# A change to a kernel

A Trainium2 kernel in Tile for eight cores. Each change is traced through the code before it is run; then its result is given, and at the end why.

## The inputs

From the reference program:

~~~python
kernel_name = 'mk_vit_tower_cls_d1_tok_img256_0c0ded'
~~~

The reference program's inputs, by name, type and shape, before any split over the cores:

~~~text
x: bfloat16 [16, 256, 56, 56]
cls_tok: bfloat16 [1, 1, 256]
L0_tok_w1: bfloat16 [768, 256]
L0_tok_b1: bfloat16 [768]
L0_tok_w2: bfloat16 [256, 256]
L0_tok_b2: bfloat16 [256]
L0_tok_pos_emb: bfloat16 [7, 7]
L0_attn_t: bfloat16 [4]
L0_attn_w_qkv: bfloat16 [256, 384]
L0_attn_mem_kv: bfloat16 [2, 4, 32, 4]
L0_attn_w_out: bfloat16 [128, 256]
L0_attn_b_out: bfloat16 [256]
L0_attn_g_out: bfloat16 [256]
L0_attn_g_pre: bfloat16 [256]
L0_ffn_attention_mask: bfloat16 [8, 1, 1, 4096]
L0_ffn_wr: bfloat16 [256, 1]
L0_ffn_br: bfloat16 [1]
L0_ffn_w1: bfloat16 [256, 1024]
L0_ffn_b1: bfloat16 [1024]
L0_ffn_w2: bfloat16 [1024, 256]
L0_ffn_b2: bfloat16 [256]
~~~

## The kernel

This version passes the check below. Parts that the changes do not touch are left out, as marked.

~~~python
import math
from contextlib import ExitStack
import ml_dtypes
import numpy as np
import concourse.bass as bass
import concourse.tile as tile
from concourse import mybir
from concourse.libnrt import (
    PhysicalAddress,
    get_dma_mask_from_physical,
    logical_to_physical_core_id,
)
BF = mybir.dt.bfloat16
F32 = mybir.dt.float32
I32 = mybir.dt.int32
AF = mybir.ActivationFunctionType
ALU = mybir.AluOpType
AX = mybir.AxisListType
ET = mybir.EngineType
NIMG = 2
NT = 25
NTOK = 3136
SEQ = 3137
KSEL = 1567
LAST = 65
SCORE = 1.0 / math.sqrt(32.0)
GROUPS = [(0, 6), (6, 12), (12, 18), (18, 25)]
SHIPS = [
    [(0, 8), (8, 16), (16, 21), (21, 25)],
    [(0, 4), (4, 8), (8, 12), (12, 16), (16, 20), (20, 23), (23, 25)],
]
def input_shard_spec():
    return {"x": (("core_a", "core_b", "hbm"), None, None, None)}
COUNTS = {}
def _bf(a):
    return np.ascontiguousarray(a.astype(ml_dtypes.bfloat16))
def _rows(t):
    return 128 if t < NT - 1 else LAST
def _np_consts():
    pack = np.zeros((128, 4, 128))
    pack[:, 0] = np.eye(128)
    for h in range(4):
        pack[h * 32 : h * 32 + 32, 1, h * 32 : h * 32 + 32] = 1
    pack[0, 2, :] = 1
    pack[0, 3, :64] = 1
    pack[1, 3, 64] = 1
    z = np.zeros((128, NT, 64))
    for t in range(NT):
# ... lines 49 to 69 left out
    io = np.tile(np.arange(1, 16, dtype=np.float32)[None], (128, 1))
    return _bf(pack), _bf(z), _bf(oh), io
def _segments(t0, n):
    w, out = t0, []
    while w < t0 + n:
        i, j = divmod(w, 14)
        m = min(t0 + n - w, 14 - j)
        out.append((w - t0, i, j, m))
        w += m
    return out
def kernel(tc, ins, outs):
    nc = tc.nc
    out = outs[0]
    dve, act, pool_e, pe, sp = nc.vector, nc.scalar, nc.gpsimd, nc.tensor, nc.sync
    pack_d, z_d, oh_d, io_d = [
        nc.inline_tensor(a, name=f"cst{i}") for i, a in enumerate(_np_consts())
    ]
    with ExitStack() as st:
        cp = st.enter_context(tc.tile_pool(name="const", bufs=1))
        wk = st.enter_context(tc.tile_pool(name="work", bufs=1))
        sm = st.enter_context(tc.tile_pool(name="small", bufs=2))
        ps = st.enter_context(
            tc.tile_pool(name="ps", bufs=6, space=bass.MemoryType.PSUM)
        )
        pacc = st.enter_context(
            tc.tile_pool(name="pacc", bufs=2, space=bass.MemoryType.PSUM)
        )
        dr = st.enter_context(
            tc.tile_pool(name="dr", bufs=1, space=bass.MemoryType.DRAM)
        )
        def psum(shape, dt=F32):
            return ps.tile(shape, dt, name="ps", tag="ps")
        def acc(shape):
            return pacc.tile(shape, F32, name="pacc", tag="pacc")
        x = ins["x"]
        def big(shape, name, tag, dt=BF, bufs=1):
            return wk.tile(shape, dt, name=name, tag=tag, bufs=bufs)
        def load_x(b):
            t = big([128, 2, 57 * 56], "xr", "s5")
            for kc in range(2):
                src = x[b, kc * 128 : kc * 128 + 128].rearrange("p r c -> p (r c)")
                eng = sp if kc == 0 else act
                eng.dma_start(out=t[:, kc, 0 : 54 * 56], in_=src[:, 112 : 56 * 56])
                eng.dma_start(out=t[:, kc, 54 * 56 : 56 * 56], in_=src[:, 0:112])
            return t
        pack = cp.tile([128, 4, 128], BF, name="pack")
        sp.dma_start(out=pack[:], in_=pack_d[:, :, :])
        w1n = big([128, 6, 256], "w1n", "s8")
        sp.dma_start(out=w1n[:], in_=ins["L0_tok_w1"].rearrange("(n p) c -> p n c", p=128))
        row1 = big([1, 768 + 256 * 3 + 1024], "row1", "s7")
        act.dma_start(
            out=row1[:, 0:768], in_=ins["L0_tok_b1"].rearrange("(o f) -> o f", o=1)
        )
        xr0 = load_x(0)
        act.dma_start(
            out=row1[:, 768:1024], in_=ins["L0_tok_b2"].rearrange("(o f) -> o f", o=1)
        )
# ... lines 127 to 138 left out
        pos = cp.tile([49, 1], BF, name="pos")
# ... lines 140 to 142 left out
        maskE = cp.tile([128, NT, 64], BF, name="maskE")
        maskL = cp.tile([128, NT, 64], BF, name="maskL")
        sp.dma_start(out=maskE[:], in_=z_d[:, :, :])
        w2n = cp.tile([128, 2, 256], BF, name="w2n")
        sp.dma_start(out=w2n[:], in_=ins["L0_tok_w2"].rearrange("(k p) c -> p k c", p=128))
        wq = cp.tile([128, 2, 384], BF, name="wq")
# ... lines 149 to 151 left out
        mem = cp.tile([128, 2, 4], BF, name="mem")
# ... lines 153 to 155 left out
        wo = cp.tile([128, 256], BF, name="wo")
        sp.dma_start(out=wo[:], in_=ins["L0_attn_w_out"][:, :])
        def bcast(src, n, name):
            t = cp.tile([128, n], BF, name=name)
            sp.dma_start(out=t[:], in_=src[:].partition_broadcast(128))
            return t
# ... lines 162 to 166 left out
        fw1 = cp.tile([128, 2, 1024], BF, name="fw1")
        sp.dma_start(out=fw1[:], in_=ins["L0_ffn_w1"].rearrange("(k p) c -> p k c", p=128))
        fw2 = cp.tile([128, 8, 256], BF, name="fw2")
        sp.dma_start(out=fw2[:], in_=ins["L0_ffn_w2"].rearrange("(k p) c -> p k c", p=128))
        io15 = cp.tile([128, 15], F32, name="io15")
        sp.dma_start(out=io15[:], in_=io_d[:, :])
        ident = pack[:, 0]
        bd = pack[:, 1]
        ones = cp.tile([128, 128], BF, name="ones")
        dve.memset(ones[:], 1.0)
        w1T = cp.tile([128, 2, 3, 8, 32], BF, name="w1T")
# ... lines 178 to 192 left out
        b1f = cp.tile([128, 6], F32, name="b1f")
        p = psum([128, 6])
        b1r = cp.tile([1, 3, 8, 32], BF, name="b1r")
        b1v = row1[:, 0:768].rearrange("o (e h t) -> o t h e", e=32, h=8, t=3)
# ... lines 197 to 199 left out
        for t in range(3):
            for g in range(2):
                pe.matmul(
                    p[:, t * 2 + g : t * 2 + g + 1],
                    lhsT=b1rf[:, (t * 2 + g) * 128 : (t * 2 + g) * 128 + 128],
                    rhs=ones[0:1, 0:1],
                    start=True,
                    stop=True,
                )
        dve.tensor_copy(b1f[:], p[:])
        class Img:
            pass
        imgs = []
        for b in range(NIMG):
            im = Img()
            im.b = b
            imgs.append(im)
        imgs[0].xr = xr0
        def g_qkv(im):
            xr_t = im.xr
            xq = xr_t[:].rearrange("p k (r c) -> p k r c", c=56)
            tmp = sm.tile([128, 2, 56, 2], BF, name="xtmp", tag="xtmp", bufs=1)
# ... lines 222 to 226 left out
            )
            im.q = big([128, 2, NTOK], "q", "s1" if im.b == 0 else "s7")
            im.k = big([128, 2, NTOK], "k", "s2" if im.b == 0 else "s8")
            im.V = big([128, NT, 8, 33], "V", "s3" if im.b == 0 else "s9")
# ... lines 231 to 240 left out
            for n in range(7):
# ... lines 242 to 261 left out
                ):
                    tt = [t for t in (tv, tv + 1) if t < NT]
                    p = psum([128, 2, 256])
                    for ti, t in enumerate(tt):
                        n_t = 128 if t < NT - 1 else 64
                        for kc in range(2):
                            pe.matmul(
                                p[:n_t, ti],
                                lhsT=xw[:, kc, t * 128 : t * 128 + n_t],
                                rhs=w1f[:, kc, 512:768],
                                start=kc == 0,
                                stop=kc == 1,
                            )
                    n_p = 128 if len(tt) == 2 else 64
                    src = p[:n_p, : len(tt)].rearrange("p t (h e) -> p t h e", h=8)
                    dst = im.V[:n_p, tt[0] : tt[-1] + 1, :, 0:32]
                    if (tv // 2) % 2 == 0:
                        dve.tensor_copy(dst, src)
                    else:
                        act.copy(dst, src)
                    tv += 2
                    yield
        def g_attn(im):
            im.aT = big([128, 2, NT * 128], "attnT", "s4" if im.b == 0 else "s6")
            pool_e.memset(im.aT[:, :, NTOK:], 0.0)
            im.rec = sm.tile([128, 26, 8], F32, name="rec", tag="rec")
            pool_e.memset(im.rec[:], 1.0)
            Es = {}
            def scores(qd, hh):
                tiles = list(range(qd * 4, min(NT, qd * 4 + 4)))
                nt = len(tiles)
                n = 128 if nt == 4 else 64
                banks = [psum([128, 4, 2, 64]) for _ in range(2)]
                add = im.b == 1
                for hx in range(2):
                    if add:
                        pe.matmul(
                            banks[hx][:n, :nt],
                            lhsT=ident[:n, :n],
                            rhs=maskL[:n, tiles[0] : tiles[0] + nt, :]
                            .unsqueeze(2)
                            .to_broadcast([n, nt, 2, 64]),
                            start=True,
                            stop=False,
                        )
                for ti, t in enumerate(tiles):
                    for g in range(2):
                        for grp in range(n // 64):
                            ts = slice(t * 128 + grp * 64, t * 128 + grp * 64 + 64)
                            for hx in range(2):
                                hl = hh * 2 + hx
                                hp = slice(hl * 32, hl * 32 + 32)
                                pe.matmul(
                                    banks[hx][grp * 64 : grp * 64 + 64, ti, g, :],
                                    lhsT=im.k[hp, g, ts],
                                    rhs=im.q[hp, g, ts],
                                    start=not add,
                                    stop=not add or (ti == nt - 1 and g == 1),
                                    tile_position=(hl * 32, grp * 64),
                                )
                if hh == 0:
                    Es[qd] = sm.tile([128, 4, 4, 2, 64], BF, name="E", tag="E")
                E = Es[qd]
                for hx in range(2):
                    hl = hh * 2 + hx
                    act.activation(
                        E[:n, hl, :nt], banks[hx][:n, :nt], AF.Exp, scale=SCORE
                    )
                    if not add:
                        (pool_e if hl >= 2 else dve).tensor_tensor(
                            E[:n, hl, :nt],
                            E[:n, hl, :nt],
                            maskE[:n, tiles[0] : tiles[0] + nt, :]
                            .unsqueeze(2)
                            .to_broadcast([n, nt, 2, 64]),
                            ALU.mult,
                        )
            def values(qd, pl):
                pr = qd * 2 + pl
                tiles = [t for t in (pr * 2, pr * 2 + 1) if t < NT]
                E = Es[qd]
# ... lines 343 to 359 left out
                for grp in range(ng):
                    rec = im.rec[:n, pr * 2 + grp, :]
                    dve.reciprocal(rec, av[grp][:n, :, 32])
                    at = sm.tile([128, 8, 32], BF, name="at", tag="at", bufs=4)
# ... lines 364 to 370 left out
                def finish():
                    transposes(pr, ats, n, len(tiles))
# ... lines 373 to 415 left out
            yield
        cst = Img()
        def g_consts1():
            pps = psum([128, 16])
            for q in range(16):
                pe.matmul(
                    pps[:, q : q + 1], lhsT=oh[:, q, :], rhs=pos[:], start=True, stop=True
                )
            eb = cp.tile([128, 2, 16], BF, name="eb")
            act.activation(eb[:, 0], pps[:], AF.Exp)
            dve.tensor_scalar(eb[:, 1], pps[:], math.sqrt(32.0), None, ALU.mult)
            zn = big([128, NT, 64], "zn", "s8")
            pool_e.tensor_scalar(zn[:], maskE[:], 3.0e4, -3.0e4, ALU.mult, ALU.add)
            for x, m in ((1, maskL), (0, maskE)):
                for w4 in range(4):
                    s = slice(w4 * 16, w4 * 16 + 16)
                    dve.tensor_tensor(
                        m[:, :, s],
                        maskE[:, :, s],
                        eb[:, x].unsqueeze(1).to_broadcast([128, NT, 16]),
                        ALU.mult,
                    )
            dve.tensor_tensor(maskL[:], maskL[:], zn[:], ALU.add)
        def rsqrt(dst, srcv, n):
            i = sm.tile([128, n], I32, name="rs_i", tag=f"rsi{n}")
            y = sm.tile([128, n], F32, name="rs_y", tag=f"rsy{n}")
            t = sm.tile([128, n], F32, name="rs_t", tag=f"rst{n}")
            dve.tensor_scalar(i[:], srcv.bitcast(I32), 1, None, ALU.arith_shift_right)
            dve.tensor_scalar(
                y[:].bitcast(I32), i[:], -1.0, float(0x5F3759DF), ALU.mult, ALU.add
            )
            for it in range(2):
# ... lines 448 to 451 left out
        def dot(dst, a, bvec):
            jk = sm.tile([128, 256], F32, name="djk", tag="djk", bufs=1)
            dve.tensor_tensor_reduce(
                jk[:], a, bvec, 1.0, 0.0, ALU.mult, ALU.add, dst
            )
        def square(on_dve, dst, src):
            if on_dve:
                dot(dst, src, src)
            else:
                jk = sm.tile([128, 256], BF, name="ajk", tag="ajk")
                act.activation(jk[:], src, AF.Square, accum_out=dst)
        def hilo(dst, src):
            n = src.shape[-1]
            dve.tensor_copy(dst[..., 0:n], src)
            dve.tensor_tensor(dst[..., n : 2 * n], src, dst[..., 0:n], ALU.subtract)
        def g_consts2():
            w2T = cst.w2T = cp.tile([128, 2, 256], BF, name="w2T")
# ... lines 469 to 475 left out
            ext = sm.tile([128, 2, 2], F32, name="ext", tag="ext")
            cst.w2e = cp.tile([128, 2, 4], BF, name="w2e")
# ... lines 478 to 490 left out
            cols = cp.tile([128, 14], F32, name="cols")
            dve.tensor_copy(cols[:], p[:])
            cst.fb1 = cols[:, 6:14]
            b1b = cp.tile([128, 2], BF, name="b1b")
            dve.tensor_copy(b1b[:], b1f[:, 4:6])
            bc = cp.tile([128, 2, 2], BF, name="bc")
# ... lines 497 to 509 left out
            brep = cp.tile([128, 2, 128], BF, name="brep")
            dve.tensor_copy(brep[:], bc[:, :, 0:1].to_broadcast([128, 2, 128]))
            cst.bias_h = bias_h = cp.tile([128, 256], BF, name="bias_h")
# ... lines 513 to 522 left out
            cst.bias_l = bias_l = cp.tile([128, 256], BF, name="bias_l")
# ... lines 524 to 528 left out
            cst.bext = bext = cp.tile([128, NT, 2], F32, name="bext")
            be = sm.tile([128, 2], F32, name="be", tag="be")
# ... lines 531 to 536 left out
            gw = cp.tile([128, 2, 384], BF, name="gw")
# ... lines 538 to 542 left out
            wc = cp.tile([128, 2, 384], BF, name="wc")
# ... lines 544 to 547 left out
            cst.wf = wf = cp.tile([128, 2, 384], BF, name="wf")
# ... lines 549 to 559 left out
            cst.brow = brow = cp.tile([128, 384], BF, name="brow")
# ... lines 561 to 580 left out
            cst.mke = cp.tile([4, 128], BF, name="mke")
            act.activation(cst.mke[:], p[0:4, 0, :], AF.Exp)
            cst.memv = cp.tile([4, 129], BF, name="memv")
            dve.tensor_copy(cst.memv[:, 0:128], p[0:4, 1, :])
            dve.memset(cst.memv[:, 128:129], 1.0)
            cst.bo4 = cp.tile([128, 256], F32, name="bo4")
            dve.tensor_scalar(cst.bo4[:], bo[:], 0.25, None, ALU.mult)
            cst.g16 = cp.tile([128, 256], F32, name="g16")
            dve.tensor_scalar(cst.g16[:], go[:], 16.0, None, ALU.mult)
            cst.brf = cp.tile([128, 1], F32, name="brf")
            dve.tensor_copy(cst.brf[:], brb[:])
            cst.swr = cp.tile([128, 1], F32, name="swr")
            dve.tensor_reduce(cst.swr[:], wr[:], AX.X, ALU.add)
            wr2 = cp.tile([128, 1], F32, name="wr2")
            dot(wr2[:], wr[:], wr[:])
            dve.tensor_scalar(wr2[:], wr2[:], 1e-30, None, ALU.max)
            nrm = cp.tile([128, 1], F32, name="nrm")
            rsqrt(nrm[:], wr2[:], 1)
            bnd = cst.bnd = cp.tile([128, 4], F32, name="bnd")
            dve.tensor_tensor(bnd[:, 0:1], nrm[:], wr2[:], ALU.mult)
            dve.tensor_scalar(bnd[:, 1:2], cst.brf[:], -1.0, None, ALU.mult)
            dve.tensor_tensor(bnd[:, 1:2], bnd[:, 1:2], cst.brf[:], ALU.max)
            dve.scalar_tensor_tensor(
                bnd[:, 2:3], bnd[:, 0:1], 16.5, bnd[:, 1:2], ALU.mult, ALU.add
            )
            dve.tensor_scalar(bnd[:, 0:1], bnd[:, 2:3], -1.001, None, ALU.mult)
            dve.tensor_scalar(bnd[:, 1:2], bnd[:, 2:3], 2.0 * 1.001 / 16.0, None, ALU.mult)
            yield
        def f32s(im, name, n=NT):
            t = sm.tile([128, n], F32, name=name, tag=name)
            setattr(im, name, t)
            return t
        def g_post1(im):
            im.h0 = big([128, NT, 256], "h0", "s1" if im.b == 0 else "s7")
            im.qke = big([128, NT, 256], "qke", "s2" if im.b == 0 else "s8")
            vq = big([128, NT * 129 + NT * 128], "vq", "s3" if im.b == 0 else "s9")
            im.v2 = vq[:, 0 : NT * 129].rearrange("p (t c) -> p t c", c=129)
            im.qT = vq[:, NT * 129 :]
            pool_e.memset(im.v2[:, :, 128:129], 1.0)
            ss, ms, hw, sr, c1, c2 = [
                f32s(im, n) for n in ("ss1", "ms", "hw", "sr", "c1", "c2")
            ]
            im.qs = sm.tile([128, NT, 4], F32, name="qs", tag="qs")
            pext = acc([128, NT, 4])
            w2T, wf = cst.w2T, cst.wf
            def proj(t0, t1):
                for ta in range(t0, t1, 2):
                    tt = list(range(ta, min(t1, ta + 2)))
                    p = psum([128, 2, 256])
                    for ti, t in enumerate(tt):
                        for k in range(2):
                            lhsT = im.aT[:, k, t * 128 : t * 128 + 128]
                            pe.matmul(
                                p[:, ti], lhsT=lhsT, rhs=w2T[:, k, :],
                                start=k == 0, stop=k == 1,
                            )
                        for k in range(2):
                            lhsT = im.aT[:, k, t * 128 : t * 128 + 128]
                            pe.matmul(
                                pext[:, t], lhsT=lhsT, rhs=cst.w2e[:, k, :],
                                start=k == 0, stop=k == 1,
                            )
                    bsrc = cst.bias_l if ta == NT - 1 else cst.bias_h
                    dve.tensor_tensor(
                        im.h0[:, ta : ta + len(tt)],
                        p[:, : len(tt)],
                        bsrc[:].unsqueeze(1).to_broadcast([128, len(tt), 256]),
                        ALU.add,
                    )
                    for t in tt:
                        square(im.b, ss[:, t : t + 1], im.h0[:, t])
                    yield
            def stats(t0, t1):
                G = t1 - t0
                g = slice(t0, t1)
                et = sm.tile([128, G, 4], F32, name="et", tag=f"et{G}")
# ... lines 657 to 661 left out
                vv = sm.tile([128, 2, G], F32, name="vv", tag=f"vv{G}")
                rr = sm.tile([128, 2, G], F32, name="rr", tag=f"rr{G}")
                msq = sm.tile([128, G], F32, name="msq", tag=f"msq{G}")
# ... lines 665 to 667 left out
                )
                dve.tensor_scalar(msq[:], msq[:], 0.0, None, ALU.max)
                dve.tensor_scalar(vv[:, 0], msq[:], 1e-5, None, ALU.add)
                dve.scalar_tensor_tensor(
                    vv[:, 1], vv[:, 0], 1e-24 / 256.0, msq[:], ALU.mult, ALU.max
                )
                rsqrt(
# ... lines 675 to 677 left out
                )
                dve.tensor_copy(sr[:, g], rr[:, 1])
                dve.tensor_scalar(c1[:, g], rr[:, 0], 1.0, None, ALU.add)
                dve.scalar_tensor_tensor(
                    c2[:, g], ms[:, g], -1.0, rr[:, 0], ALU.mult, ALU.mult
                )
                yield
            def qkv2(t0, t1):
                G = t1 - t0
                g = slice(t0, t1)
                for t in range(t0, t1):
                    pool_e.tensor_scalar(
                        im.h0[:, t], im.h0[:, t], c1[:, t : t + 1], c2[:, t : t + 1],
                        ALU.mult, ALU.add,
                    )
                    p = psum([128, 384])
                    for k in range(2):
                        pe.matmul(
                            p[:],
                            lhsT=im.aT[:, k, t * 128 : t * 128 + 128],
                            rhs=wf[:, k, :],
                            start=k == 0,
                            stop=False,
                        )
                    pe.matmul(
                        p[:],
                        lhsT=pack[:, 2 if t < NT - 1 else 3],
                        rhs=cst.brow[:],
                        start=False,
                        stop=True,
                    )
                    act.activation(
                        im.qke[:, t], p[:, 0:256], AF.Exp, scale=sr[:, t : t + 1]
                    )
                    if t % 2 or im.b:
                        dve.tensor_scalar(
                            im.v2[:, t, 0:128], p[:, 256:384], sr[:, t : t + 1], None,
                            ALU.mult,
                        )
                    else:
                        act.activation(
                            im.v2[:, t, 0:128], p[:, 256:384], AF.Copy,
                            scale=sr[:, t : t + 1],
                        )
                qv = im.qke[:, g, 0:128].rearrange("p t (h d) -> p t h d", h=4)
                dve.tensor_reduce(im.qs[:, g], qv, AX.X, ALU.add)
                dve.reciprocal(im.qs[:, g], im.qs[:, g])
                pool_e.tensor_tensor(
                    qv,
                    qv,
                    im.qs[:, g].unsqueeze(3).to_broadcast([128, G, 4, 32]),
                    ALU.mult,
                )
                yield
            def ctx(t0, t1):
                for t in range(t0, t1):
                    n = _rows(t)
                    pe.matmul(
                        pc[0][:], lhsT=im.qke[:n, t, 128:256], rhs=im.v2[:n, t],
                        start=t == 0, stop=False,
                    )
                yield
                p = psum([128, 8, 128], BF)
                for t in range(t0, t1):
                    pe.transpose(p[:, t - t0, :], im.qke[:, t, 0:128], ident)
                act.copy(
                    im.qT[:, t0 * 128 : t1 * 128],
                    p[:, : t1 - t0].rearrange("p a b -> p (a b)"),
                )
                yield
            pc = []
            G0, G1, G2, G3 = GROUPS
            for f, gr in (
                (proj, G0), (stats, G0), (proj, G1), (stats, G1), (qkv2, G0),
                (proj, G2), (stats, G2), (qkv2, G1), (None, 0), (ctx, G0),
                (proj, G3), (stats, G3), (qkv2, G2), (ctx, G1), (qkv2, G3),
                (ctx, G2), (ctx, G3),
            ):
                if f is None:
                    pc.append(acc([128, 129]))
                else:
                    yield from f(*gr)
            pc = pc[0]
            pe.matmul(pc[:], lhsT=cst.mke[:], rhs=cst.memv[:], start=False, stop=True)
            kr = im.kr = sm.tile([128, 1], F32, name="kr", tag="kr")
            dve.reciprocal(kr[:], pc[:, 128:129])
            dve.tensor_scalar(kr[:], kr[:], 32.0 ** -0.5, None, ALU.mult)
            cx = sm.tile([128, 128], BF, name="cx", tag="cx")
            dve.scalar_tensor_tensor(
                cx[:], pc[:, 0:128], kr[:], bd, ALU.mult, ALU.mult
            )
            p = psum([128, 128], BF)
            pe.transpose(p[:], cx[:], ident)
            cxT = sm.tile([128, 128], BF, name="cxT", tag="cxT")
            dve.tensor_copy(cxT[:], p[:])
            pm = psum([128, 256])
            pe.matmul(pm[:], lhsT=cxT[:], rhs=wo[:], start=True, stop=True)
            M = im.M = sm.tile([128, 2, 256], BF, name="M", tag="M")
            dve.tensor_tensor(M[:, 0], pm[:], cst.bo4[:], ALU.add)
            dve.tensor_tensor(M[:, 1], M[:, 0], cst.g16[:], ALU.mult)
            me = sm.tile([128, 2], F32, name="me", tag="me")
            im.me = sm.tile([128, 4], BF, name="me4", tag="me4")
            dve.tensor_reduce(me[:, 0:1], M[:, 1], AX.X, ALU.add)
            dot(me[:, 1:2], M[:, 1], wr[:])
            hilo(im.me, me[:])
            yield
        def g_post2(im):
            im.h1 = big([128, NT, 256], "h1", "s5" if im.b == 0 else "s1")
            im.a2 = big([128, NT, 256], "a2", "s4" if im.b == 0 else "s2")
            h1, a2 = im.h1, im.a2
            ssy, ry, ss2, m2, r2, r2p, m2r, wt = [
# ... lines 789 to 791 left out
            def pass1(t0, t1):
                for ta in range(t0, t1, 2):
                    tt = list(range(ta, min(t1, ta + 2)))
                    p = psum([128, 2, 256])
                    for ti, t in enumerate(tt):
                        qTt = im.qT[:, t * 128 : t * 128 + 128]
                        pe.matmul(p[:, ti], lhsT=qTt, rhs=im.M[:, 0], start=True, stop=True)
                        pe.matmul(pext[:, t], lhsT=qTt, rhs=im.me[:], start=True, stop=True)
                    for ti, t in enumerate(tt):
                        jk = sm.tile([128, 256], BF, name="ajk", tag="ajk")
# ... lines 802 to 809 left out
            def pass2(t0, t1):
# ... lines 811 to 824 left out
                G = t1 - t0
                et = sm.tile([128, G, 4], F32, name="et", tag=f"et{G}")
# ... lines 827 to 834 left out
                tm = sm.tile([128, 2, G], F32, name="tm", tag=f"tm{G}")
# ... lines 836 to 845 left out
                vv = sm.tile([128, G], F32, name="vv2", tag=f"vvv{G}")
# ... lines 847 to 878 left out
        def g_thr(im):
            wt = im.wt
            lo = sm.tile([128, 2], F32, name="lo", tag="lo")
            dve.tensor_copy(lo[:], cst.bnd[:, 0:2])
            for it in range(7):
                T = sm.tile([128, 15], F32, name="T", tag="T")
                dve.tensor_scalar(
                    T[:], io15[:], lo[:, 1:2], lo[:, 0:1], ALU.mult, ALU.add
                )
                cmpt = sm.tile([128, NT, 15], BF, name="cmp", tag="cmp")
                dve.tensor_tensor(
                    cmpt[:],
                    wt[:].unsqueeze(2).to_broadcast([128, NT, 15]),
                    T[:].unsqueeze(1).to_broadcast([128, NT, 15]),
                    ALU.is_ge,
                )
                p = psum([128, 75])
                cf = cmpt[:].rearrange("p t c -> p (t c)")
                for q in range(5):
                    pe.matmul(
                        p[:], lhsT=ones[:], rhs=cf[:, q * 75 : q * 75 + 75],
                        start=q == 0, stop=q == 4,
                    )
                yield
                cnt = sm.tile([128, 15], F32, name="cnt", tag="cnt")
                dve.tensor_reduce(
                    cnt[:], p[:].rearrange("p (t c) -> p c t", c=15), AX.X, ALU.add
                )
                ge = sm.tile([128, 15], F32, name="ge", tag="ge")
                nge = sm.tile([128, 1], F32, name="nge", tag="nge")
                dve.tensor_scalar(
                    ge[:], cnt[:], float(KSEL), None, ALU.is_ge, ALU.add, accum_out=nge[:]
                )
                lo2 = sm.tile([128, 2], F32, name="lo", tag="lo")
                dve.scalar_tensor_tensor(
                    lo2[:, 0:1], nge[:], lo[:, 1:2], lo[:, 0:1], ALU.mult, ALU.add
                )
                dve.tensor_scalar(lo2[:, 1:2], lo[:, 1:2], 1.0 / 16.0, None, ALU.mult)
                lo = lo2
            wm = f32s(im, "wm")
            dve.scalar_tensor_tensor(wm[:], wt[:], lo[:, 0:1], wt[:], ALU.is_ge, ALU.mult)
            yield
        land = dr.tile([7, NIMG, NTOK + 1, 256], BF, name="land")
        outv = out.rearrange("(r two) s d -> two r s d", two=2)
        sent = []
        def ship(cc, b, i, oc):
            s = len(sent)
            sent.append((b, i))
# ... lines 927 to 929 left out
            for arm in tc.SwitchCoreId([ET.Pool, ET.SP]):
# ... lines 931 to 936 left out
                    def send(dst, src):
                        cc.remote_dma(
                            dst, src, remote_sem=cc.sems[s], pid=pa.pnc,
                            routing_id=pa.rid, dma_engine_mask=mask,
                        )
# ... lines 942 to 947 left out
                else:
                    if s == 0:
                        cc.wait_entry_barrier(synchronizes=[land[:]])
                    sp.dma_start(
                        out=out[b, 1 + r0 : 1 + r1].rearrange("(t p) d -> p t d", p=128),
                        in_=oc[:, 0:nf, :],
                    )
                    if e == NT:
                        sp.dma_start(out=out[b, 1 + r1 :], in_=oc[0:64, nf, :])
                        sp.dma_start(out=out[b, 0:1], in_=oc[64:65, nf, :])
        def receive(cc, s):
            kb, ki = sent[s]
            ka, ke = SHIPS[kb][ki]
            k0, k1 = ka * 128, min(ke * 128, NTOK)
            for arm in tc.SwitchCoreId([ET.Pool, ET.SP]):
# ... lines 963 to 972 left out
                if ke == NT:
                    total *= 2
                cc.wait_inc(cc.sems[s], total, acquire=[land[:]])
                sp.dma_start(
                    out=outv[kb, 1:8, 1 + k0 : 1 + k1].rearrange(
# ... lines 978 to 985 left out
        def g_ffn(im, cc):
# ... lines 987 to 993 left out
            def up(sub):
# ... lines 995 to 997 left out
                aT = sm.tile([128, 2, 512], BF, name="aT", tag="aT")
                pp = [psum([128, 512]) for _ in range(2)]
                for t in tt:
                    n = _rows(t)
                    o = (t - a) * 128
                    dg = sm.tile([128, 128], BF, name="dg", tag="dg", bufs=3)
# ... lines 1004 to 1015 left out
                hT = sm.tile([128, 8, 512], BF, name="hT", tag="hT")
# ... lines 1017 to 1032 left out
            def down(sub):
                a, e, si = sub
                hT = hts[sub]
                for t in range(a, e):
# ... lines 1037 to 1048 left out
                    if sa not in ocs:
                        ocs[sa] = sm.tile([128, 8, 256], BF, name="oc", tag="oc")
# ... lines 1051 to 1055 left out
                    if wait and t == a + 1:
                        receive(cc, wait.pop())
                        yield
                if si is not None:
                    ship(cc, b, si, ocs[si])
                    wait.append(len(sent) - 1)
                    yield
            wait = []
            hts, ocs = {}, {}
            yield from up(subs[0])
            for i, sub in enumerate(subs):
                if i + 1 < len(subs):
                    yield from up(subs[i + 1])
                yield from down(sub)
            receive(cc, wait.pop())
            yield
        def run(plan):
            state = {k: [v[0], v[1], v[2], v[3], v[4], 0] for k, v in plan.items()}
            done = set()
            def key(k):
                _, n, a, b, _, i = state[k]
                return a + (b - a) * i / n
            while state:
                ready = [k for k, v in state.items() if all(d in done for d in v[4])]
                k = min(ready, key=key)
                try:
                    next(state[k][0])
                    state[k][5] += 1
                except StopIteration:
                    COUNTS[k] = state[k][5]
                    done.add(k)
                    del state[k]
        def g_load(b):
            imgs[b].xr = load_x(b)
            yield
        def g_c1():
            g_consts1()
            yield
        with tc.collective(
            replica_groups=[list(range(8))], shared_outs=[land[:]], sems=11
        ) as cc:
            A, B = imgs
            run(
                {
                    "qkvA": (g_qkv(A), 42, 0, 22, ()),
                    "c1": (g_c1(), 1, 22, 22, ("qkvA",)),
                    "ldB": (g_load(1), 1, 22, 22, ("qkvA",)),
                    "attA": (g_attn(A), 40, 22, 58, ("c1",)),
                    "c2": (g_consts2(), 5, 22, 30, ("c1",)),
                    "qkvB": (g_qkv(B), 42, 26, 60, ("ldB", "c2")),
                    "p1A": (g_post1(A), 30, 60, 85, ("attA", "c2")),
                    "p2A": (g_post2(A), 50, 85, 106, ("p1A", "qkvB")),
                    "thA": (g_thr(A), 8, 106, 118, ("p2A",)),
                    "attB": (g_attn(B), 40, 60, 108, ("qkvB", "attA")),
                    "ffA": (g_ffn(A, cc), 96, 117, 215, ("thA",)),
                    "p1B": (g_post1(B), 30, 108, 150, ("attB",)),
                    "p2B": (g_post2(B), 50, 150, 190, ("p1B",)),
                    "thB": (g_thr(B), 8, 190, 205, ("p2B",)),
                    "ffB": (g_ffn(B, cc), 96, 215, 300, ("thB", "ffA")),
                }
            )
            print("STEPS", COUNTS)
~~~

## The check

Each version is built for the chip and then run in the instruction-level simulator with its race detector on. The run must end, and the outputs must be finite and agree with the reference within bounds. A version can fail by a data race, a semaphore race, a deadlock, NaN or inf, wrong values, a read of memory that it has not written, or a refusal by the build. The simulator fills memory that was never written with NaN and refuses most reads of bytes that still belong to an earlier tile. Tile gives a tile its slot at its first write; tiles of one tag take their slots in the order in which the code first writes them, while other ready work may be reordered; a deadlock over slots is found when the kernel is built. The race detector takes semaphore waits and drains, with what follows from them, as order. Queue order serves between TensorE's matmuls and transposes, except in the row-tile case below; on another engine it does not order a compute instruction's write after an earlier compute instruction's read, whatever the distance. It also counts as data races, when nothing orders them, two engines on one PSUM bank and 32-partition quadrant, reads included; two matmuls from different row tiles of one tiling mode into one bank and quadrant; and two Pool instructions in which different Q7 cores both read or both write the same 16 partitions, the cores being counted from each operand's start partition. A wait on an engine's compute instruction covers its earlier compute instructions. Most reads of SBUF or PSUM bytes last written under another tensor's name are refused, padding included.

## Change 1, to the kernel above

~~~diff
--- before.py
+++ after.py
@@ -31,7 +31,6 @@
 ]
 def input_shard_spec():
     return {"x": (("core_a", "core_b", "hbm"), None, None, None)}
-COUNTS = {}
 def _bf(a):
     return np.ascontiguousarray(a.astype(ml_dtypes.bfloat16))
 def _rows(t):
@@ -77,6 +76,8 @@
         out.append((w - t0, i, j, m))
         w += m
     return out
+class Img:
+    pass
 def kernel(tc, ins, outs):
     nc = tc.nc
     out = outs[0]
@@ -102,8 +103,26 @@
         def acc(shape):
             return pacc.tile(shape, F32, name="pacc", tag="pacc")
         x = ins["x"]
+        slots = {
+            k: wk.tile([128, n], BF, name=k, tag=k)
+            for k, n in (("s4", 6400), ("s5", 6400), ("s7", 6400), ("s9", 6600))
+        }
         def big(shape, name, tag, dt=BF, bufs=1):
+            if tag in slots:
+                v = slots[tag][: shape[0], : math.prod(shape[1:])]
+                if len(shape) == 2:
+                    return v
+                d = " ".join("abc"[: len(shape) - 1])
+                return v.rearrange(
+                    f"p ({d}) -> p {d}", **dict(zip("abc", shape[1:]))
+                )
             return wk.tile(shape, dt, name=name, tag=tag, bufs=bufs)
+        mode = Img()
+        mode.exact = False
+        def keep(im, name, shape, dt=F32):
+            if not hasattr(im, name):
+                setattr(im, name, sm.tile([128] + shape, dt, name=name, tag=name))
+            return getattr(im, name)
         def load_x(b):
             t = big([128, 2, 57 * 56], "xr", "s5")
             for kc in range(2):
@@ -207,8 +226,6 @@
                     stop=True,
                 )
         dve.tensor_copy(b1f[:], p[:])
-        class Img:
-            pass
         imgs = []
         for b in range(NIMG):
             im = Img()
@@ -284,10 +301,73 @@
         def g_attn(im):
             im.aT = big([128, 2, NT * 128], "attnT", "s4" if im.b == 0 else "s6")
             pool_e.memset(im.aT[:, :, NTOK:], 0.0)
-            im.rec = sm.tile([128, 26, 8], F32, name="rec", tag="rec")
+            keep(im, "rec", [26, 8])
             pool_e.memset(im.rec[:], 1.0)
             Es = {}
+            def scores_exact(qd, hh):
+                tiles = list(range(qd * 4, min(NT, qd * 4 + 4)))
+                nt = len(tiles)
+                n = 128 if nt == 4 else 64
+                if hh == 0:
+                    Es[qd] = sm.tile([128, 4, 4, 2, 64], BF, name="E", tag="E")
+                E = Es[qd]
+                for hl in (hh * 2, hh * 2 + 1):
+                    hp = slice(hl * 32, hl * 32 + 32)
+                    p = psum([128, 4, 2, 64])
+                    for ti, t in enumerate(tiles):
+                        for g in range(2):
+                            for grp in range(n // 64):
+                                gs = slice(grp * 64, grp * 64 + 64)
+                                ts = slice(t * 128 + grp * 64, t * 128 + grp * 64 + 64)
+                                pe.matmul(
+                                    p[gs, ti, g, :],
+                                    lhsT=maskL[gs, t, :],
+                                    rhs=ident[gs, gs],
+                                    start=True,
+                                    stop=False,
+                                    tile_position=(grp * 64, grp * 64),
+                                )
+                                pe.matmul(
+                                    p[gs, ti, g, :],
+                                    lhsT=im.q[hp, g, ts],
+                                    rhs=im.k[hp, g, ts],
+                                    start=False,
+                                    stop=True,
+                                    tile_position=(hl * 32, grp * 64),
+                                )
+                    scr = sm.tile([128, 8, 512], BF, name="hT", tag="hT")
+                    flat = scr[:].rearrange("p a b -> p (a b)")
+                    z = flat[:, 0:1024].bitcast(F32).rearrange(
+                        "p (t g s) -> p t g s", t=4, g=2
+                    )
+                    eq = flat[:, 1024:1536].rearrange("p (t g s) -> p t g s", t=4, g=2)
+                    mx = flat[:, 1536:1552].bitcast(F32).rearrange("p (t g) -> p t g", t=4)
+                    dve.tensor_reduce(mx[:n, :nt], p[:n, :nt], AX.X, ALU.max)
+                    dve.tensor_tensor(
+                        z[:n, :nt],
+                        p[:n, :nt],
+                        mx[:n, :nt].unsqueeze(3).to_broadcast([n, nt, 2, 64]),
+                        ALU.subtract,
+                    )
+                    act.activation(eq[:n, :nt], z[:n, :nt], AF.Exp, scale=SCORE)
+                    p = psum([128, 4, 2, 64])
+                    for ti in range(nt):
+                        for g in range(2):
+                            for grp in range(n // 64):
+                                gs = slice(grp * 64, grp * 64 + 64)
+                                pe.matmul(
+                                    p[gs, ti, g, :],
+                                    lhsT=eq[gs, ti, g, :],
+                                    rhs=ident[gs, gs],
+                                    start=True,
+                                    stop=True,
+                                    tile_position=(grp * 64, grp * 64),
+                                )
+                    dve.tensor_copy(E[:n, hl, :nt], p[:n, :nt])
             def scores(qd, hh):
+                if mode.exact:
+                    scores_exact(qd, hh)
+                    return
                 tiles = list(range(qd * 4, min(NT, qd * 4 + 4)))
                 nt = len(tiles)
                 n = 128 if nt == 4 else 64
@@ -425,7 +505,7 @@
             act.activation(eb[:, 0], pps[:], AF.Exp)
             dve.tensor_scalar(eb[:, 1], pps[:], math.sqrt(32.0), None, ALU.mult)
             zn = big([128, NT, 64], "zn", "s8")
-            pool_e.tensor_scalar(zn[:], maskE[:], 3.0e4, -3.0e4, ALU.mult, ALU.add)
+            pool_e.tensor_scalar(zn[:], maskE[:], 1.0e30, -1.0e30, ALU.mult, ALU.add)
             for x, m in ((1, maskL), (0, maskE)):
                 for w4 in range(4):
                     s = slice(w4 * 16, w4 * 16 + 16)
@@ -607,9 +687,7 @@
             dve.tensor_scalar(bnd[:, 1:2], bnd[:, 2:3], 2.0 * 1.001 / 16.0, None, ALU.mult)
             yield
         def f32s(im, name, n=NT):
-            t = sm.tile([128, n], F32, name=name, tag=name)
-            setattr(im, name, t)
-            return t
+            return keep(im, name, [n])
         def g_post1(im):
             im.h0 = big([128, NT, 256], "h0", "s1" if im.b == 0 else "s7")
             im.qke = big([128, NT, 256], "qke", "s2" if im.b == 0 else "s8")
@@ -620,7 +698,7 @@
             ss, ms, hw, sr, c1, c2 = [
                 f32s(im, n) for n in ("ss1", "ms", "hw", "sr", "c1", "c2")
             ]
-            im.qs = sm.tile([128, NT, 4], F32, name="qs", tag="qs")
+            keep(im, "qs", [NT, 4])
             pext = acc([128, NT, 4])
             w2T, wf = cst.w2T, cst.wf
             def proj(t0, t1):
@@ -682,6 +760,63 @@
                     c2[:, g], ms[:, g], -1.0, rr[:, 0], ALU.mult, ALU.mult
                 )
                 yield
+            def kmax():
+                im.kx = sm.tile([128, 8, 256], BF, name="oc", tag="oc")
+                flat = im.kx[:].rearrange("p a b -> p (a b)")
+                im.kmrow = flat[:, 0:256].bitcast(F32)
+                im.qkz = flat[:, 256:768].bitcast(F32)
+                kz = flat[:, 768:896]
+                dgk = flat[:, 896:1024]
+                mx = flat[:, 1024:1076].bitcast(F32)
+                km = flat[:, 1080:1082].bitcast(F32)
+                im.qmx = flat[:, 1088:1096].bitcast(F32)
+                im.mke = flat[0:4, 1152:1280]
+                for t in range(NT):
+                    p = psum([128, 128])
+                    for k in range(2):
+                        pe.matmul(
+                            p[:],
+                            lhsT=im.aT[:, k, t * 128 : t * 128 + 128],
+                            rhs=wf[:, k, 128:256],
+                            start=k == 0,
+                            stop=False,
+                        )
+                    pe.matmul(
+                        p[:],
+                        lhsT=pack[:, 2 if t < NT - 1 else 3],
+                        rhs=cst.brow[:, 128:256],
+                        start=False,
+                        stop=True,
+                    )
+                    act.activation(kz, p[:], AF.Copy, scale=sr[:, t : t + 1])
+                    pt = psum([128, 128], BF)
+                    pe.transpose(pt[:], kz, ident)
+                    dve.tensor_reduce(mx[:, t : t + 1], pt[:, 0 : _rows(t)], AX.X, ALU.max)
+                dve.tensor_reduce(mx[:, NT : NT + 1], mem[:, 0, :], AX.X, ALU.max)
+                dve.tensor_reduce(km, mx, AX.X, ALU.max)
+                dve.tensor_scalar(dgk, ident, km, None, ALU.mult)
+                p = psum([128, 128])
+                pe.matmul(p[:], lhsT=ones[:], rhs=dgk, start=True, stop=True)
+                dve.tensor_copy(im.kmrow, p[:])
+                pt = psum([128, 128], BF)
+                pe.transpose(pt[0:4, :], mem[:, 0, :], ident)
+                z = im.qkz[0:4, 0:128]
+                dve.tensor_tensor(z, pt[0:4, :], im.kmrow[0:4], ALU.subtract)
+                act.activation(im.mke, z, AF.Exp)
+                yield
+            def qk_exact(t, p):
+                z, mq, st = im.qkz, im.qmx, sr[:, t : t + 1]
+                qv = p[:, 0:128].rearrange("p (h d) -> p h d", h=4)
+                zq = z[:, 0:128].rearrange("p (h d) -> p h d", h=4)
+                dve.tensor_reduce(mq, qv, AX.X, ALU.max)
+                dve.tensor_tensor(
+                    zq, qv, mq.unsqueeze(2).to_broadcast([128, 4, 32]), ALU.subtract
+                )
+                dve.tensor_scalar(z[:, 0:128], z[:, 0:128], st, None, ALU.mult)
+                dve.scalar_tensor_tensor(
+                    z[:, 128:256], p[:, 128:256], st, im.kmrow, ALU.mult, ALU.subtract
+                )
+                act.activation(im.qke[:, t], z, AF.Exp)
             def qkv2(t0, t1):
                 G = t1 - t0
                 g = slice(t0, t1)
@@ -706,9 +841,12 @@
                         start=False,
                         stop=True,
                     )
-                    act.activation(
-                        im.qke[:, t], p[:, 0:256], AF.Exp, scale=sr[:, t : t + 1]
-                    )
+                    if mode.exact:
+                        qk_exact(t, p)
+                    else:
+                        act.activation(
+                            im.qke[:, t], p[:, 0:256], AF.Exp, scale=sr[:, t : t + 1]
+                        )
                     if t % 2 or im.b:
                         dve.tensor_scalar(
                             im.v2[:, t, 0:128], p[:, 256:384], sr[:, t : t + 1], None,
@@ -747,19 +885,29 @@
                 yield
             pc = []
             G0, G1, G2, G3 = GROUPS
-            for f, gr in (
+            exact = mode.exact
+            early = (proj, stats)
+            steps = (
                 (proj, G0), (stats, G0), (proj, G1), (stats, G1), (qkv2, G0),
                 (proj, G2), (stats, G2), (qkv2, G1), (None, 0), (ctx, G0),
                 (proj, G3), (stats, G3), (qkv2, G2), (ctx, G1), (qkv2, G3),
                 (ctx, G2), (ctx, G3),
-            ):
+            )
+            if exact:
+                steps = (
+                    [q for q in steps if q[0] in early]
+                    + [(kmax, ())]
+                    + [q for q in steps if q[0] not in early]
+                )
+            for f, gr in steps:
                 if f is None:
                     pc.append(acc([128, 129]))
                 else:
                     yield from f(*gr)
             pc = pc[0]
-            pe.matmul(pc[:], lhsT=cst.mke[:], rhs=cst.memv[:], start=False, stop=True)
-            kr = im.kr = sm.tile([128, 1], F32, name="kr", tag="kr")
+            mke = im.mke if exact else cst.mke[:]
+            pe.matmul(pc[:], lhsT=mke, rhs=cst.memv[:], start=False, stop=True)
+            kr = keep(im, "kr", [1])
             dve.reciprocal(kr[:], pc[:, 128:129])
             dve.tensor_scalar(kr[:], kr[:], 32.0 ** -0.5, None, ALU.mult)
             cx = sm.tile([128, 128], BF, name="cx", tag="cx")
@@ -772,11 +920,11 @@
             dve.tensor_copy(cxT[:], p[:])
             pm = psum([128, 256])
             pe.matmul(pm[:], lhsT=cxT[:], rhs=wo[:], start=True, stop=True)
-            M = im.M = sm.tile([128, 2, 256], BF, name="M", tag="M")
+            M = keep(im, "M", [2, 256], BF)
             dve.tensor_tensor(M[:, 0], pm[:], cst.bo4[:], ALU.add)
             dve.tensor_tensor(M[:, 1], M[:, 0], cst.g16[:], ALU.mult)
-            me = sm.tile([128, 2], F32, name="me", tag="me")
-            im.me = sm.tile([128, 4], BF, name="me4", tag="me4")
+            me = sm.tile([128, 2], F32, name="mes", tag="mes")
+            keep(im, "me", [4], BF)
             dve.tensor_reduce(me[:, 0:1], M[:, 1], AX.X, ALU.add)
             dot(me[:, 1:2], M[:, 1], wr[:])
             hilo(im.me, me[:])
@@ -1082,36 +1230,81 @@
                     next(state[k][0])
                     state[k][5] += 1
                 except StopIteration:
-                    COUNTS[k] = state[k][5]
                     done.add(k)
                     del state[k]
-        def g_load(b):
-            imgs[b].xr = load_x(b)
+        def g_load(im):
+            im.xr = load_x(im.b)
             yield
         def g_c1():
             g_consts1()
             yield
+        def g_check(im):
+            for j, t in enumerate((im.rec, im.qs, im.kr)):
+                v = t[:] if j == 2 else t[:].rearrange("p a b -> p (a b)")
+                n = v.shape[-1]
+                for c, (lim, op) in enumerate(((1e-25, ALU.is_ge), (1e25, ALU.is_le))):
+                    jk = sm.tile([128, 256], F32, name="djk", tag="djk", bufs=1)
+                    dve.tensor_scalar(
+                        jk[:, :n], v, lim, None, op, ALU.add,
+                        accum_out=okc[:, im.b, 2 * j + c : 2 * j + c + 1],
+                    )
+            yield
+        def g_guard(front):
+            tot = sm.tile([128, 1], F32, name="tot", tag="tot", bufs=1)
+            bad = sm.tile([128, 1], BF, name="bad", tag="bad", bufs=1)
+            badi = sm.tile([1, 1], I32, name="badi", tag="badi", bufs=1)
+            dve.tensor_reduce(
+                tot[:], okc[:].rearrange("p a b -> p (a b)"), AX.X, ALU.add
+            )
+            full = NIMG * 2 * (26 * 8 + NT * 4 + 1)
+            dve.tensor_scalar(bad[:], tot[:], full - 0.5, None, ALU.is_lt)
+            p = psum([128, 1])
+            pe.matmul(p[0:1], lhsT=ones[:, 0:1], rhs=bad[:], start=True, stop=True)
+            dve.tensor_copy(badi[:], p[0:1])
+            yield
+            flag = nc.values_load(badi[0:1, 0:1], min_val=0, max_val=128)
+            with tc.If(flag > 0):
+                mode.exact = True
+                run(front())
+                mode.exact = False
+            yield
+        okc = cp.tile([128, NIMG, 6], F32, name="okc")
         with tc.collective(
             replica_groups=[list(range(8))], shared_outs=[land[:]], sems=11
         ) as cc:
             A, B = imgs
-            run(
-                {
+            def front():
+                return {
                     "qkvA": (g_qkv(A), 42, 0, 22, ()),
-                    "c1": (g_c1(), 1, 22, 22, ("qkvA",)),
-                    "ldB": (g_load(1), 1, 22, 22, ("qkvA",)),
-                    "attA": (g_attn(A), 40, 22, 58, ("c1",)),
-                    "c2": (g_consts2(), 5, 22, 30, ("c1",)),
-                    "qkvB": (g_qkv(B), 42, 26, 60, ("ldB", "c2")),
-                    "p1A": (g_post1(A), 30, 60, 85, ("attA", "c2")),
-                    "p2A": (g_post2(A), 50, 85, 106, ("p1A", "qkvB")),
-                    "thA": (g_thr(A), 8, 106, 118, ("p2A",)),
-                    "attB": (g_attn(B), 40, 60, 108, ("qkvB", "attA")),
-                    "ffA": (g_ffn(A, cc), 96, 117, 215, ("thA",)),
-                    "p1B": (g_post1(B), 30, 108, 150, ("attB",)),
-                    "p2B": (g_post2(B), 50, 150, 190, ("p1B",)),
-                    "thB": (g_thr(B), 8, 190, 205, ("p2B",)),
-                    "ffB": (g_ffn(B, cc), 96, 215, 300, ("thB", "ffA")),
+                    "ldB": (g_load(B), 1, 22, 22, ("qkvA",)),
+                    "attA": (g_attn(A), 40, 22, 58, ("qkvA",)),
+                    "qkvB": (g_qkv(B), 42, 26, 60, ("ldB",)),
+                    "p1A": (g_post1(A), 30, 60, 85, ("attA",)),
+                    "p2A": (g_post2(A), 50, 85, 108, ("p1A", "qkvB")),
+                    "thA": (g_thr(A), 8, 108, 122, ("p2A",)),
+                    "attB": (g_attn(B), 40, 60, 88, ("qkvB", "attA")),
+                    "p1B": (g_post1(B), 30, 88, 120, ("attB",)),
                 }
-            )
-            print("STEPS", COUNTS)
+            def redo():
+                plan = front()
+                plan["ldA"] = (g_load(A), 1, 0, 0, ())
+                q = plan["qkvA"]
+                plan["qkvA"] = q[:4] + (("ldA",),)
+                return plan
+            plan = front()
+            for k in ("ldB", "attA"):
+                plan[k] = plan[k][:4] + (("c1",),)
+            plan["qkvB"] = plan["qkvB"][:4] + (("ldB", "c2"),)
+            plan["p1A"] = plan["p1A"][:4] + (("attA", "c2"),)
+            plan |= {
+                "c1": (g_c1(), 1, 22, 22, ("qkvA",)),
+                "c2": (g_consts2(), 5, 22, 30, ("c1",)),
+                "ckA": (g_check(A), 1, 95, 96, ("p1A",)),
+                "ckB": (g_check(B), 1, 120, 120, ("p1B",)),
+                "gd": (g_guard(redo), 2, 120.1, 120.2, ("ckB", "thA")),
+                "ffA": (g_ffn(A, cc), 96, 120.2, 220, ("gd",)),
+                "p2B": (g_post2(B), 50, 121, 165, ("gd",)),
+                "thB": (g_thr(B), 8, 165, 180, ("p2B",)),
+                "ffB": (g_ffn(B, cc), 96, 220, 300, ("thB", "ffA")),
+            }
+            run(plan)
~~~

### Trace

1. Hunks in order.
- `COUNTS` and its print go. `Img` moves to module level.
- `slots`: one tile each for s4, s5, s7 (6400 bf16) and s9 (6600). `big` returns views of them.
- `mode` and `keep` are added. `rec`, `qs`, `kr`, `M`, `me` and all `f32s` statistics become one tile per image. The F32 `me` moves to tag `mes`.
- `scores_exact`: PSUM tag ps, SBUF tag hT.
- `zn` uses 1e30 instead of 3e4.
- `kmax` (tag oc), `qk_exact`, and a reordered step list when exact.
- `g_check`, `g_guard`, `okc`, `tot`, `bad`, `badi`, a `tc.If`.
- The plan is rebuilt. p1B now runs at 88 to 120, beside p2A at 85 to 108.

2. Slot sizes. On s4, attnT needs 2*25*128 = 6400 and a2 needs 25*256 = 6400. On s5, xr needs 2*57*56 = 6384 and h1 6400. On s7, row1 needs 768+768+1024 = 2560, q 2*3136 = 6272, h0 6400. On s9, V needs 25*8*33 = 6600 and vq 3225+3200 = 6425. All fit. For V the pattern is `p (a b c) -> p a b c` with 25, 8, 33; a 2-D request returns the plain slice, which suits row1 and vq. The sizes equal the old tag maxima, so space grows only by `okc`, `mes` and three one-element tiles.

3. Does sharing one tile lose an order that the slot release used to give? The views overlap in one tensor, so write-after-read is tracked from the accesses. h1 of A enters s5 only in p2A, which depends on qkvB, the last reader of xr. q of B enters s7 only after c2 in the outer plan, so after the printed row1 loads and their users up to c2. The name rule is met more easily, since both uses carry one tensor name. No order is lost.

4. `zn`: for maskE 1, 1e30*1 - 1e30 = 0; for 0, -1e30, finite in bf16. The identity matmul in `scores` multiplies it by 1 or 0, giving -1e30 or 0. The qk sum keeps it near -1e30, and Exp with SCORE gives 0. maskE is read by Pool before DVE multiplies it, a tracked write after read. No NaN follows.

5. `g_check` counts. Lengths are 26*8 = 208, 25*4 = 100 and 1, two tests each: 618 per image, 1236 for both. `full = NIMG * 2 * (26 * 8 + NT * 4 + 1)` is 4*309 = 1236. Columns 2*j+c run 0 to 5 for each image, so all 12 of `okc` are written before the reduce. jk is 256 wide, and 208 fits. `rec` is memset to 1.0 over all rows, `qs` is written for all four groups, `kr` over 128 rows. The accumulating `tensor_scalar` has the form already used for `nge`.

6. Could ordinary values trip the flag? A pad row of the last tile has zero aT and a zero column in pack[:, 3] for rows above 64, so p is 0, qke is 1 and qs is 1/32, provided sr is finite. The second variance floor is about 1e-5*1e-24/256 = 4e-32, whose inverse root is near 5e15, finite. Ordinary softmax sums lie far inside 1e-25 to 1e25. If all pass, tot is 1236 > 1235.5, bad is 0, the matmul with `ones[:, 0:1]` gives 0, and the branch is skipped. The load of `badi` follows its DVE write by a tracked dependency.

7. Is ckA written before gd reads? gd lists only ckB and thA. ckA becomes ready after p1A with key 95; gd has 120.1, and `run` takes the smallest ready key, so ckA goes first. thA implies p2A, and ckB implies p1B, so the front is wholly traced before `tc.If`.

8. Skipped branch: does anything read afterwards point at a tile written only inside? The redo rebinds im.h0 and im.qT of B to views of s7 and s9, and h1 and a2 of A to s5 and s4: the same tensors the outer front wrote. M, me, the statistics, wt and wm come from `keep`, which returns the existing tile. A's q, k, V and B's aT get fresh tiles inside, but p2B and ffA do not read them in the printed lines. The hidden lines of g_post2 might store another tile; that cannot be judged.

9. Accumulator slots (pacc, 2 bufs) with the new overlap. p1A takes pext and pc. Then come p2A's pext and p1B's pext, then p1B's pc at its first `ctx`. That pc waits for a pacc slot, likely until p2A's pext is released. Does p2A wait on p1B? Its inputs from p1A, qT, M and me of A among them, are complete by then. No cycle in printed lines. Inside the branch kx takes one oc slot per image, two in all.

10. Legality of the branch, which is built even if skipped. `scores_exact` accumulates a 64-row mask matmul and a 32-row qk matmul in one bank. They are different tiling modes; within each mode different grp values write different quadrants, and one p serves one hl. The Trainium skill says `first_mm` clears a bank's bits on the quadrants written, not the data: each earlier pair is already complete when the next start comes, so sums survive. DVE operations take at most one PSUM tensor, as the skill requires: p with mx, pt with kmrow, p with kmrow. The byte ranges of flat are even and disjoint: mx 1024:1076 is 26 floats, km 1080:1082 one, qmx 1088:1096 four. Max reductions go to F32. The size-changing bitcast of a view is not shown elsewhere; no printed line refuses it.

11. Redo plan: `q[:4] + (("ldA",),)` leaves five fields, and qkvA reads im.xr only at its first step, after ldA. `kmax` is called with `()`, matching its signature. `mode.exact` is set while the nested `run` traces, with no yield inside.

12. Weighing: no certain fault is met. The riskiest new access is p2B and ffA reading data across the conditional; the `slots` lookup in `big` and `return getattr(im, name)` in `keep` close it. Remaining doubt lies with hidden g_post2 lines, bitcasts and slots around the branch. The forecast is that the version passes.

Verdict before the run: it passes the check (chance of passing: 71 in 100).

### Result

The version passed the check.

## Why change 1 passed

A near version read memory that it had not written, or went out of bounds:

~~~text
concourse.bass_interp.WorkerFailure: Worker process crashed during simulation: 1 (exit code 1), 2 (exit code 1), 3 (exit code 1), 4 (exit code 1), 5 (exit code 1), 6 (exit code 1), 7 (exit code 1), 8 (exit code 1)
Worker 1 raised RuntimeError: Attempt to read data for sbuf tensor vq_10313 (id: 653) accessed memory that's potentially conflicting with
- vq_3743 (line 107, id: 241)
(The other workers' errors are in this exception's `raised`, and on stderr.)
~~~

From that version to this one:

~~~diff
--- before.py
+++ after.py
@@ -104,5 +104,17 @@
             return pacc.tile(shape, F32, name="pacc", tag="pacc")
         x = ins["x"]
+        slots = {
+            k: wk.tile([128, n], BF, name=k, tag=k)
+            for k, n in (("s4", 6400), ("s5", 6400), ("s7", 6400), ("s9", 6600))
+        }
         def big(shape, name, tag, dt=BF, bufs=1):
+            if tag in slots:
+                v = slots[tag][: shape[0], : math.prod(shape[1:])]
+                if len(shape) == 2:
+                    return v
+                d = " ".join("abc"[: len(shape) - 1])
+                return v.rearrange(
+                    f"p ({d}) -> p {d}", **dict(zip("abc", shape[1:]))
+                )
             return wk.tile(shape, dt, name=name, tag=tag, bufs=bufs)
         mode = Img()
~~~

The easiest place to break is the join after `with tc.If(flag > 0):`. While the branch is traced, `run(front())` calls `big` again and rebinds Python attributes: `im.qT` and `im.h0` of image B (tags s9 and s7), `im.h1` and `im.a2` of image A (s5 and s4). `p2B` and `ffA` are traced later and use those last bindings, although ordinary inputs skip the branch at run time.

In the near version each call ended in `wk.tile(...)`, so the branch made a new tensor on the same bytes. Its message shows this: a read as vq_10313 met bytes belonging to vq_3743. The reader is likely `qTt = im.qT[...]` in `pass1` of image B: the outer `p1B` wrote the bytes as one `vq`, while the skipped branch held the writes of the other.

Here `if tag in slots:` returns a view of the one tile made before any branch, so both passes use one tensor name. The four keys are those of the four large buffers named above; `keep` does the same for statistics, `M` and `me`. The deciding rule is the check's statement that most reads of SBUF or PSUM bytes last written under another tensor's name are refused, and the message shows it at work.

On a chip. No chip run of this version is shown, and a pass in the simulator leaves that open.

The trace in hindsight. The forecast was right. Steps 8 and 12 decided it: the redo rebinds views of the same tensors.

Step 4 is false in "giving -1e30 or 0": at allowed positions `maskL` holds `eb[:, 1]`, the position value times sqrt(32), so the product is that bias or about -1e30. Step 2 is false in "space grows only by `okc`, `mes`": `mes` replaces an equal 8-byte tile, since the old tags `me` and `me4` became `mes` and `me`. Step 10 is wrong to call the ranges of `flat` byte ranges: they count bf16 elements, which is why 1024:1076 holds 26 floats; that they are even and disjoint still holds.

Step 9 rested on the left-out allocation of `p2A`'s `pext`, and step 8 left hidden `g_post2` lines open. The pass settles both for this build, and also the doubt in step 10 about the size-changing bitcast. The branch's arithmetic on inputs that raise the flag: not run, likely.

To carry over. When a block is traced a second time inside a conditional, list each tile handle it rebinds that later code reads, and check that each is the same tensor the outer pass wrote.
